# A change to a kernel

A Trainium2 kernel in raw Bass. Each change is traced through the code before it is run; then its result is given, and at the end why.

## The inputs

From the reference program:

~~~python
kernel_name = 'mk_vit_tower_postln_d1_tok_img768_r4_eac02f'
~~~

The reference program's inputs, by name, type and shape:

~~~text
x: float32 [16, 96, 96, 3]
L0_tok_W: float32 [768, 192]
L0_tok_b: float32 [192]
L0_attn_w_qkv: float32 [2304, 192]
L0_attn_w_out: float32 [192, 768]
L0_attn_b_out: float32 [192]
L0_attn_scale: float32 [12]
L0_ffn_Wr: float32 [192, 8]
L0_ffn_br: float32 [8]
L0_ffn_Wgu: float32 [8, 192, 384]
L0_ffn_bgu: float32 [8, 384]
L0_ffn_Wd: float32 [8, 192, 192]
L0_ffn_bd: float32 [8, 192]
~~~

## The kernel

This version passes the check below. Parts that the changes do not touch are left out, as marked.

~~~python
import math
import concourse.bass as bass
from concourse import mybir
from contextlib import ExitStack
D = 192
DA, DB = 128, 64
PD, NC = 768, 6
B, SEQ = 16, 36
T = B * SEQ
TH = T // 2
H, DH = 12, 64
NP = H // 2
E, FI = 8, 192
NPAIR = E // 2
NT = 3 * NPAIR
IMG = 3
GRP = IMG * SEQ
SIZES = [GRP] * (B // IMG) + [SEQ * (B % IMG)] * (B % IMG > 0)
GU_ORDER = [3, 0, 1, 2]
OFFS = [GRP * g for g in range(len(SIZES))]
NG = len(SIZES)
BANK = 512
HB = 4
NB = H // HB
LN_EPS, NORM_EPS = 1e-5, 1e-8
ALPHA, LIMIT = 1.702, 7.0
MASKED = -2.0 ** 126
C_TOKB, C_SCALE, C_BR, C_BGU, C_IOTA, C_WR, C_BD = 0, 2, 8, 16, 40, 48, 64
C_SMALL = C_BD + D
BOUT_ROW = 64
STG = 4
STGW = 768
XW = T + 2 * 128
TD = 96
ND = T // TD
def vit_layer(nc, xT, w_tok, w_qkv_a, w_qkv_b, w_out, w_gu_a, w_gu_b, w_down, small, out):
    f32, f32r, bf16, u32 = mybir.dt.float32, mybir.dt.float32r, mybir.dt.bfloat16, mybir.dt.uint32
    ALU = mybir.AluOpType
    ACT = mybir.ActivationFunctionType
    X = mybir.AxisListType.X
    ctx = ExitStack()
    with ctx:
        def sb(name, shape, dt=f32):
            return ctx.enter_context(nc.sbuf_tensor(name, shape, dt))
        def sem(name):
            return ctx.enter_context(nc.semaphore(name))
        def f(ap):
            return ap.bitcast(f32)
        reg_a = sb("reg_a", [128, 15696], f32r)
# ... lines 50 to 55 left out
        minus_r = sb("minus_r", [128, 128], f32r)
        fold_r = sb("fold_r", [128, 128], f32r)
        small_hi = sb("small_hi", [128, 16 + D], f32r)
        small_lo = sb("small_lo", [128, 16 + D], f32r)
        filler = sb("filler", [128, BANK], bf16)
        mask_l = sb("mask_l", [128, GRP], bf16)
        mask_r = sb("mask_r", [128, HB * GRP], bf16)
        xw = reg_a[:, 0:NC * 2 * XW].rearrange("p (s k n) -> p s k n", s=NC, k=2)
        V = reg_a[:, 0:NG * 2 * PD].rearrange("p (g k n) -> p g k n", g=NG, k=2)
        Q = reg_a[:, 9216:9216 + 2 * NP * GRP].rearrange("p (k m n) -> p k m n", k=2, m=NP)
        K = reg_a[:, 10512:10512 + 4 * NP * GRP].rearrange("p (k m a n) -> p k m a n", k=2, m=NP, a=2)
        PT = reg_a[:, 13104:13104 + 2 * H * GRP].rearrange("p (k n) -> p k n", k=2)
        acts = reg_a[:, 0:2 * NT * T].rearrange("p (a c k n) -> p a c k n", a=2, c=NT, k=2)
        wqkv = reg_b[:, 0:4 * 3 * PD].rearrange("p (s c k n) -> p s c k n", s=3, c=2, k=2)
        wgu = reg_b[:, :].rearrange("p (s c k n) -> p s c k n", s=NPAIR, c=2, k=2)
        wout = reg_c[:, 0:2 * NC * D].rearrange("p (s k c n) -> p s k c n", s=2, k=2, c=3)
        hT = reg_c[:, 2304:2304 + 3 * T].rearrange("p (k n) -> p k n", k=3)
        oT = reg_c[:, 4032:4032 + 2 * NP * GRP].rearrange("p (k m n) -> p k m n", k=2, m=NP)
        wd = reg_c[:, 0:2 * NT * D].rearrange("p (s k c n) -> p s k c n", s=4, k=2, c=3)
        stage = sb("stage", [128, STG, STGW])
        reg_q = sb("reg_q", [128, 12 * T])
        qk_raw = reg_q[:, :].rearrange("p (m n) -> p m n", m=12)
# ... lines 78 to 80 left out
        Pr = sb("Pr", [128, 2, H * GRP])
# ... lines 82 to 89 left out
        ident = sb("ident", [128, 128])
# ... lines 91 to 110 left out
        ps = ctx.enter_context(nc.psum_tensor("ps", [128, 8, BANK], f32))
        def halves(bank):
            return ps[:, bank:bank + 2, 0:TH]
        def two(ap):
            return ap.rearrange("p (a n) -> p a n", a=2)
        s_stage = [sem(f"s_stage{i}") for i in range(STG)]
        s_xst = [sem(f"s_xst{i}") for i in range(NC)]
        s_small = sem("s_small")
        s_out = [sem(f"s_out{i}") for i in range(2)]
        (s_filler, s_fill, s_sel, s_const, s_smprep, s_smhi, s_smlo, s_xhi, s_xlo, s_whi, s_wlo, s_w6lo, s_tok, s_hthi, s_htlo,
         s_qk, s_raw, s_sq, s_ssq, s_ssk, s_sshi, s_sslo, s_nsum, s_nsqrt, s_nln, s_r, s_v, s_vhi, s_vlo,
         s_qn, s_kn, s_kn0, s_klo0, s_eps0, s_rec0, s_r0, s_qhi, s_qlo, s_khi, s_klo, s_s, s_mx, s_sub, s_e, s_rinv, s_p, s_pt, s_pthi, s_ptlo, s_pv,
         s_ohi, s_olo, s_op, s_st, s_mv, s_ve, s_rstd, s_h1, s_ht1, s_h1hi, s_h1lo, s_rt, s_lg, s_top, s_ti,
         s_gap, s_egap, s_rs, s_p1, s_p2, s_sel2, s_w2, s_wt, s_wthi, s_wtlo, s_gu, s_g, s_sig, s_glu, s_wbc,
         s_glw, s_u, s_act, s_ahi, s_alo, s_dn, s_zst, s_zmv, s_zve, s_zrstd, s_res) = [
            sem(n) for n in (
                "s_filler s_fill s_sel s_const s_smprep s_smhi s_smlo s_xhi s_xlo s_whi s_wlo s_w6lo s_tok s_hthi s_htlo "
                "s_qk s_raw s_sq s_ssq s_ssk s_sshi s_sslo s_nsum s_nsqrt s_nln s_r s_v s_vhi s_vlo "
                "s_qn s_kn s_kn0 s_klo0 s_eps0 s_rec0 s_r0 s_qhi s_qlo s_khi s_klo s_s s_mx s_sub s_e s_rinv s_p s_pt s_pthi s_ptlo s_pv "
                "s_ohi s_olo s_op s_st s_mv s_ve s_rstd s_h1 s_ht1 s_h1hi s_h1lo s_rt s_lg s_top s_ti "
                "s_gap s_egap s_rs s_p1 s_p2 s_sel2 s_w2 s_wt s_wthi s_wtlo s_gu s_g s_sig s_glu s_wbc "
                "s_glw s_u s_act s_ahi s_alo s_dn s_zst s_zmv s_zve s_zrstd s_res").split()]
        pieces = []
        for c in range(NC):
            pieces.append(([(xT[c], 0, 128, 0, T), (w_tok[c], 0, 128, T, 256)], XW, xstage[:, c], xw[:, c]))
        def add_weight(loads, n, dst):
            pieces.append((loads, n, stage[:, (len(pieces) - NC) % STG, 0:n], dst))
        for s in range(3):
# ... lines 139 to 147 left out
        P_QKV, P_OUT = NC, NC + 6
        P_GU = P_OUT + 2
        P_DN = P_GU + 2 * NPAIR
# ... lines 151 to 153 left out
        def arrival(k):
            return (s_xst[k] if k < NC else s_stage[(k - NC) % STG]), arrived[k]
        def w_ready(k):
            return k - NC
# ... lines 158 to 160 left out
        def slot_read(use):
            n = uses.index(use)
            if n < 4:
                return None
            kind, j = uses[n - 4]
            return {"qk": s_raw, "sum": s_nsqrt, "v": s_vlo}[kind], j + 1
        def down_bank(j):
            return 3 + j if j < ND // 2 else j - ND // 2
        def gu_bank(a, c, u):
            return 6 + u if a == 1 and c % 2 and u < 2 else u
# ... lines 171 to 186 left out
                sp.wait_ge(s_out[i], 16 * (ND // 2))
        @block.gpsimd
        def _(pool):
            nc.gpsimd.memset(filler[:, :], 0.0).then_inc(s_filler, 1)
            for t, value in ((ident[:, :], 0.0), (fold_f, 0.0), (onehot_f, 0.0), (mask_lf, 0.0), (half[:, :], -0.5),
                             (euler[:, :], math.e)):
                nc.gpsimd.memset(t, value).then_inc(s_fill, 1)
            nc.gpsimd.memset(mask_rf, MASKED).then_inc(s_fill, 1)
            pool.wait_ge(s_fill, 7)
            nc.gpsimd.memset(f(K[64:128, :, :, 0]), 0.0).then_inc(s_fill, 1)
            pool.wait_ge(s_fill, 8)
            nc.gpsimd.memset(f(K[0:64, :, :, 1]), 0.0).then_inc(s_fill, 1)
            pool.wait_ge(s_fill, 9)
            def fill(ap, base, pattern, value, n):
                pool.wait_ge(s_sel, n)
                nc.gpsimd.affine_select(out=ap, in_=ap, compare_op=ALU.not_equal, fill=value, base=base,
                                        pattern=pattern, channel_multiplier=1).then_inc(s_sel, 1)
            nc.gpsimd.affine_select(out=ident[:, :], in_=ident[:, :], compare_op=ALU.not_equal, fill=1.0, base=0,
                                    pattern=[[-1, 128]], channel_multiplier=1).then_inc(s_sel, 1)
            fold3 = fold_f.rearrange("p (a n) -> p a n", a=2)
            fill(fold3, 0, [[0, 2], [-1, 64]], 1.0, 1)
            fill(fold3, -64, [[0, 2], [-1, 64]], 1.0, 2)
# ... lines 209 to 212 left out
            def w_lo(k):
                _, n, place, dst = pieces[k]
                pool.wait_ge(*arrival(k))
                pool.wait_ge(s_whi, w_ready(k) + 1)
                if P_GU + 2 <= k:
                    pool.wait_ge(s_v, NG)
                if P_DN <= k:
                    pool.wait_ge(s_op, NG)
                nc.gpsimd.tensor_tensor(dst[:, 1, :], place, f(dst[:, 0, :]), ALU.subtract).then_inc(s_wlo, 1)
            for k in range(P_QKV + 1, P_QKV + 6):
                w_lo(k)
            for m in range(7, 12):
                pool.wait_ge(s_sq, m + 1)
                if m > 7:
                    pool.wait_ge(s_ssk, m - 7)
                nc.gpsimd.tensor_tensor(ss[:, 1], ss[:, 1], sq[:, m % 2], ALU.add).then_inc(s_ssk, 1)
            for k in range(P_OUT, P_GU + 2):
                w_lo(k)
            def k_norm(g):
                n, o = SIZES[g], OFFS[g]
                kk = qk_raw[:, NP:2 * NP, o:o + n]
                if g == 1:
                    pool.wait_ge(s_r, 2)
                    pool.wait_ge(s_raw, 12)
                nc.gpsimd.tensor_tensor(kk, kk, rnorm[:, 1:2, o:o + n].to_broadcast([128, NP, n]),
                                        ALU.mult).then_inc(s_kn, 1)
            def k_lo(g):
                n, o = SIZES[g], OFFS[g]
                pool.wait_ge(s_kn, g)
                pool.wait_ge(s_khi, 2 * (g + 1))
                pool.wait_ge(s_s, g)
                for a in range(2):
                    r = slice(64 * a, 64 * a + 64)
                    if a == 1:
                        pool.wait_ge(s_klo, 2 * g - 1)
                    nc.gpsimd.tensor_tensor(K[r, 1, :, a, 0:n], qk_raw[r, NP:2 * NP, o:o + n], f(K[r, 0, :, a, 0:n]),
                                            ALU.subtract).then_inc(s_klo, 1)
                pool.wait_ge(s_klo, 2 * g)
            def probs(g):
                n = SIZES[g]
                pool.wait_ge(s_rinv, g + 1)
                pool.wait_ge(s_e, H * (g + 1))
                pp = Pr[0:n, g % 2, 0:H * n].rearrange("p (h j) -> p h j", h=H)
                nc.gpsimd.tensor_tensor(pp, pp, rinv[0:n, :].unsqueeze(2).to_broadcast([n, H, n]),
                                        ALU.mult).then_inc(s_p, 1)
            def root(g, n, ve, done):
                pool.wait_ge(ve, g + 1)
                nc.gpsimd.tensor_tensor(rstd[0:n, :], var_e[0:n, :], half[0:n, :], ALU.pow).then_inc(done, 1)
            def gap_exp(g):
                n = SIZES[g]
                pool.wait_ge(s_gap, g + 1)
                nc.gpsimd.tensor_tensor(rt[0:n, 3:4], euler[0:n, :], rt[0:n, 2:3], ALU.pow).then_inc(s_egap, 1)
            def expert(a, c):
                u = NT * a + c
                t = tmp[:, u % 4]
                pool.wait_ge(s_g, u + 1)
                pool.wait_ge(s_sig, u + 1)
                nc.gpsimd.tensor_tensor(t[:, 1], t[:, 0], t[:, 1], ALU.mult).then_inc(s_glu, 1)
                pool.wait_ge(s_wbc, u + 1)
                pool.wait_ge(s_glu, u + 1)
                nc.gpsimd.tensor_tensor(t[:, 1], t[:, 1], t[:, 2], ALU.mult).then_inc(s_glw, 1)
            for i in range(-1, 19):
                for c in {7: (1,), 8: (3,), 11: (7,), 14: (9,)}.get(i, ()):
                    expert(0, c)
                for c in {6: (3,)}.get(i, ()):
                    w_lo(P_GU + 2 + c)
                if 0 <= i < NG - 1:
                    k_lo(i + 1)
                for c in {18: (11,)}.get(i, ()):
                    expert(0, c)
                for c in {5: (1,)}.get(i, ()):
                    w_lo(P_GU + 2 + c)
                if 3 <= i < NG + 3:
                    gap_exp(i - 3)
                for c in {4: (0,), 5: (2,), 7: (4,)}.get(i, ()):
                    w_lo(P_GU + 2 + c)
                for c in {8: (4, 5), 10: (6,), 11: (8,), 14: (10,)}.get(i, ()):
# ... lines 290 to 308 left out
        def _(act):
            def w_hi(k):
                _, n, place, dst = pieces[k]
                act.wait_ge(*arrival(k))
                if k >= P_DN:
                    act.wait_ge(s_op, NG)
                elif k >= P_GU + 2:
                    act.wait_ge(s_v, NG)
                nc.scalar.activation(dst[:, 0, :], place, ACT.Copy).then_inc(s_xhi if k < NC else s_whi, 1)
            w_hi(0)
            act.wait_ge(s_small, 16)
            nc.scalar.activation(small_hi[:, :], sm[:, C_WR:C_SMALL], ACT.Copy).then_inc(s_smhi, 1)
            for c in range(1, NC):
                w_hi(c)
# ... lines 323 to 328 left out
            def root(t):
                act.wait_ge(s_nsum, t + 1)
                nc.scalar.activation(two(rnorm[:, t]), halves(slot["sum", t]), ACT.Sqrt).then_inc(s_nsqrt, 1)
            def ss_hi(t):
                act.wait_ge(s_ssk if t else s_ssq, 5)
                nc.scalar.activation(ss_r[:, t, 0], ss[:, t], ACT.Copy).then_inc(s_sshi, 1)
            act.wait_ge(s_const, 1)
            w_next = P_QKV + 2
            for m in range(12):
# ... lines 338 to 340 left out
                if m % 6 >= 3:
                    act.wait_ge(s_ssk if m >= 6 else s_ssq, m % 6 - 2)
                dst = ss[:, m // 6] if m % 6 == 0 else sq[:, m % 2]
                if m in (7, 8):
# ... lines 345 to 350 left out
            def v_hi(g):
                n = SIZES[g]
                act.wait_ge(s_v, g + 1)
                nc.scalar.activation(V[0:n, g, 0].rearrange("p (a n) -> p a n", a=2),
                                     ps[0:n, slot["v", g]:slot["v", g] + 2, 0:PD // 2], ACT.Copy).then_inc(s_vhi, 1)
            def norm_ln(t):
                act.wait_ge(s_nsqrt, t + 1)
                nc.scalar.activation(rnorm[:, t, GRP:T], rnorm[:, t, GRP:T], ACT.Ln, bias=small_eps[:, :]).then_inc(s_nln, 1)
            def norm_exp(t):
                act.wait_ge(s_nln, t + 1)
                nc.scalar.activation(rnorm[:, t, GRP:T], rnorm[:, t, GRP:T], ACT.Exp, scale=-0.5).then_inc(s_r, 1)
            def k_hi(g):
                n, o = SIZES[g], OFFS[g]
                if g == 0:
                    act.wait_ge(s_kn0, 1)
                else:
                    act.wait_ge(s_kn, g)
                    act.wait_ge(s_s, g)
                for a in range(2):
                    r = slice(64 * a, 64 * a + 64)
                    nc.scalar.activation(K[r, 0, :, a, 0:n], qk_raw[r, NP:2 * NP, o:o + n], ACT.Copy).then_inc(s_khi, 1)
            def q_hi(g):
                n, o = SIZES[g], OFFS[g]
                act.wait_ge(s_qn, g + 1)
                if g >= 1:
                    act.wait_ge(s_s, g)
                nc.scalar.activation(Q[:, 0, :, 0:n], qk_raw[:, 0:NP, o:o + n], ACT.Copy).then_inc(s_qhi, 1)
            def o_hi(g):
                n = SIZES[g]
                act.wait_ge(s_pv, g + 1)
                if g >= 1:
                    act.wait_ge(s_op, g)
                for a in range(2):
                    nc.scalar.activation(oT[64 * a:64 * a + 64, 0, :, 0:n].rearrange("p (b m) n -> p b m n", b=NB),
                                         ps[64 * a:64 * a + 64, 3:6, 0:HB * n].rearrange(
                                             "p b (m a n) -> p b m a n", m=2, a=2)[:, :, :, a], ACT.Copy)\
                        .then_inc(s_ohi, 1)
            def pt_hi(g):
                n = SIZES[g]
                act.wait_ge(s_pt, g + 1)
                if g >= 1:
                    act.wait_ge(s_pv, g)
                for b in range(NB):
                    nc.scalar.activation(PT[0:n, 0, b * HB * n:(b + 1) * HB * n], ps[0:n, 3 + b, 0:HB * n],
                                         ACT.Copy).then_inc(s_pthi, 1)
            def h1_hi(g):
                n, o = SIZES[g], OFFS[g]
                act.wait_ge(s_ht1, g + 1)
                nc.scalar.activation(h1T[:, 0:2, o:o + n], ps[:, 7, 0:2 * n].rearrange("p (k n) -> p k n", k=2),
                                     ACT.Copy).then_inc(s_h1hi, 1)
            def exps(g):
                n = SIZES[g]
                act.wait_ge(s_sub, g + 1)
                if g >= 1:
                    if g >= 2:
                        act.wait_ge(s_pt, g - 1)
                    act.wait_ge(s_rinv, g)
                for h in range(H):
                    nc.scalar.activation(Pr[0:n, g % 2, h * n:(h + 1) * n], ps[0:n, h // HB, (h % HB) * n:(h % HB + 1) * n],
                                         ACT.Exp, accum_out=psum_e[0:n, h:h + 1])\
                        .then_inc(s_e, 1)
            def w_hi_t(g):
                n, o = SIZES[g], OFFS[g]
                act.wait_ge(s_wt, g + 1)
                nc.scalar.activation(w2T[:, o:o + n], ps[0:40, 7, 256:256 + n], ACT.Copy).then_inc(s_wthi, 1)
            def expert(a, c):
                u = NT * a + c
                t = tmp[:, u % 4]
                act.wait_ge(s_g, u + 1)
                if u >= 4:
                    act.wait_ge(s_act, u - 3)
                nc.scalar.activation(t[:, 1], t[:, 0], ACT.Sigmoid, scale=ALPHA).then_inc(s_sig, 1)
                act.wait_ge(s_gu, 3 * u + 3)
                nc.scalar.activation(t[:, 2], ps[:, gu_bank(a, c, 2), 0:TH], ACT.Copy).then_inc(s_wbc, 1)
                if u >= 1:
                    act_hi(u - 1)
            def act_hi(u):
                act.wait_ge(s_act, u + 1)
                if u == NT:
                    act.wait_ge(s_pv, NG)
                nc.scalar.activation(acts[:, u // NT, u % NT, 0], tmp[:, u % 4, 4], ACT.Copy).then_inc(s_ahi, 1)
            def first_root(t):
                act.wait_ge(s_rec0, t + 1)
                nc.scalar.activation(rnorm[:, t, 0:GRP], rnorm[:, t, 0:GRP], ACT.Sqrt).then_inc(s_r0, 1)
            ss_hi(1)
            first_root(0)
            v_hi(0)
            v_hi(1)
            root(1)
            q_hi(0)
            first_root(1)
            v_hi(2)
            k_hi(0)
            v_hi(3)
            norm_ln(0)
            norm_ln(1)
            norm_exp(0)
            norm_exp(1)
            v_hi(4)
            v_hi(5)
            for i in range(0, 18):
                for c in {9: (3,), 13: (8,), 14: (10,)}.get(i, ()):
# ... lines 453 to 456 left out
                    exps(i - 1)
                for c in {7: (0,)}.get(i, ()):
                    expert(0, c)
                if 2 <= i < NG + 2:
                    o_hi(i - 2)
                for c in {8: (2,), 10: (5, 6), 17: (11,)}.get(i, ()):
                    expert(0, c)
                for c in {3: (0,), 5: (2, 3), 6: (4,), 8: (5,)}.get(i, ()):
                    w_hi(P_GU + 2 + c)
                if i < NG - 1:
                    k_hi(i + 1)
                if i < NG - 1:
                    q_hi(i + 1)
                for c in {9: (4,), 13: (9,)}.get(i, ()):
                    expert(0, c)
                if 4 <= i < NG + 4:
                    w_hi_t(i - 4)
                for c in {11: (7,)}.get(i, ()):
                    expert(0, c)
                if 1 <= i < NG + 1:
                    pt_hi(i - 1)
                if 3 <= i < NG + 3:
# ... lines 479 to 488 left out
        def _(dve):
            def x_lo(c):
                _, n, place, dst = pieces[c]
                dve.wait_ge(*arrival(c))
                dve.wait_ge(s_xhi if c < NC else s_whi, c + 1 if c < NC else 1)
                nc.vector.tensor_tensor(dst[:, 1, :], place, f(dst[:, 0, :]), ALU.subtract)\
                    .then_inc(s_xlo if c < NC else s_w6lo, 1)
            x_lo(0)
            dve.wait_ge(s_small, 16)
            nc.vector.reciprocal(inv_scale[:, :], sm[:, C_SCALE:C_SCALE + NP]).then_inc(s_smprep, 1)
            nc.vector.tensor_scalar_add(bup1[:, :], sm[:, C_BGU:C_BGU + 2 * NT].rearrange(
                "p (s u k) -> p s u k", s=NPAIR, u=2)[:, :, 1], 1.0).then_inc(s_smprep, 1)
            dve.wait_ge(s_smhi, 1)
            nc.vector.tensor_tensor(small_lo[:, :], sm[:, C_WR:C_SMALL], f(small_hi[:, :]),
                                    ALU.subtract).then_inc(s_smlo, 1)
            nc.vector.memset(small_eps[:, :], NORM_EPS)
            nc.vector.memset(w2[:, :], 0.0)
# ... lines 506 to 508 left out
            nc.vector.scalar_tensor_tensor(out=two(hT[:, 2]), in0=halves(4), scalar=sm[:, C_TOKB:C_TOKB + 1],
                                           in1=two(f(hT[:, 0])), op0=ALU.add, op1=ALU.subtract).then_inc(s_htlo, 1)
            dve.wait_ge(s_hthi, 2)
            up = slice(64, 128)
            nc.vector.scalar_tensor_tensor(out=two(hT[up, 1]), in0=ps[up, 6:8, 0:TH],
                                           scalar=sm[up, C_TOKB + 1:C_TOKB + 2], in1=two(f(hT[up, 1])),
                                           op0=ALU.add, op1=ALU.subtract).then_inc(s_htlo, 1)
            dve.wait_ge(s_sel, 7)
            nc.vector.tensor_copy(ident_r[:, :], ident[:, :])
# ... lines 518 to 522 left out
            def ss_lo(t):
                dve.wait_ge(s_sshi, t + 1)
                nc.vector.tensor_tensor(ss_r[:, t, 1], ss[:, t], f(ss_r[:, t, 0]), ALU.subtract).then_inc(s_sslo, 1)
            dve.wait_ge(s_smprep, 1)
            for m in range(12):
# ... lines 528 to 531 left out
                else:
                    nc.vector.tensor_copy(two(qk_raw[:, m]), halves(slot["qk", m])).then_inc(s_raw, 1)
                if 1 <= m < NP:
                    if m > 1:
# ... lines 536 to 540 left out
            def v_lo(g):
                n = SIZES[g]
                dve.wait_ge(s_vhi, g + 1)
                nc.vector.tensor_tensor(V[0:n, g, 1].rearrange("p (a n) -> p a n", a=2),
                                        ps[0:n, slot["v", g]:slot["v", g] + 2, 0:PD // 2],
                                        f(V[0:n, g, 0]).rearrange("p (a n) -> p a n", a=2),
                                        ALU.subtract).then_inc(s_vlo, 1)
            def q_norm(g):
                n, o = SIZES[g], OFFS[g]
                qq = qk_raw[:, 0:NP, o:o + n]
                if g == 0:
                    dve.wait_ge(s_r0, 1)
                    dve.wait_ge(s_raw, NP)
                elif g == 1:
                    dve.wait_ge(s_r, 1)
                nc.vector.tensor_tensor(qq, qq, rnorm[:, 0:1, o:o + n].to_broadcast([128, NP, n]),
                                        ALU.mult).then_inc(s_qn, 1)
            def q_split(g):
                n, o = SIZES[g], OFFS[g]
                qq = qk_raw[:, 0:NP, o:o + n]
                dve.wait_ge(s_qhi, g + 1)
                nc.vector.tensor_tensor(Q[:, 1, :, 0:n], qq, f(Q[:, 0, :, 0:n]),
                                        ALU.subtract).then_inc(s_qlo, 1)
            def row_max(g):
                n = SIZES[g]
                dve.wait_ge(s_s, g + 1)
                nc.vector.reduce_max(mx_r[0:n, :], ps[0:n, 0:NB, 0:HB * n].rearrange("p b (h j) -> p b h j", h=HB),
                                     X).then_inc(s_mx, 1)
            def sum_recip(g):
                n = SIZES[g]
                dve.wait_ge(s_e, H * (g + 1))
                if g >= 1:
                    dve.wait_ge(s_p, g)
                nc.vector.reciprocal(rinv[0:n, :], psum_e[0:n, :]).then_inc(s_rinv, 1)
            def o_lo(g):
                n = SIZES[g]
                for a in range(2):
                    dve.wait_ge(s_ohi, 2 * (g + 1))
                    r = slice(64 * a, 64 * a + 64)
                    nc.vector.tensor_tensor(oT[r, 1, :, 0:n].rearrange("p (b m) n -> p b m n", b=NB),
                                            ps[r, 3:6, 0:HB * n].rearrange("p b (m a n) -> p b m a n", m=2, a=2)[:, :, :, a],
                                            f(oT[r, 0, :, 0:n]).rearrange("p (b m) n -> p b m n", b=NB),
                                            ALU.subtract).then_inc(s_olo, 1)
            def pt_lo(g):
                n = SIZES[g]
                for b in range(NB):
                    dve.wait_ge(s_pthi, NB * g + b + 1)
                    cols = slice(b * HB * n, (b + 1) * HB * n)
                    nc.vector.tensor_tensor(PT[0:n, 1, cols], ps[0:n, 3 + b, 0:HB * n], f(PT[0:n, 0, cols]),
                                            ALU.subtract).then_inc(s_ptlo, 1)
            def h1_lo(g):
                n, o = SIZES[g], OFFS[g]
                dve.wait_ge(s_h1hi, g + 1)
                nc.vector.tensor_tensor(h1T[:, 2, o:o + n], ps[:, 7, 0:n], f(h1T[:, 0, o:o + n]),
                                        ALU.subtract).then_inc(s_h1lo, 1)
                nc.vector.tensor_tensor(h1T[up, 1, o:o + n], ps[up, 7, n:2 * n], f(h1T[up, 1, o:o + n]),
                                        ALU.subtract).then_inc(s_h1lo, 1)
            def w_lo_t(g):
                n, o = SIZES[g], OFFS[g]
                dve.wait_ge(s_wthi, g + 1)
                nc.vector.tensor_tensor(w2T[32:40, o:o + n], ps[32:40, 7, 256:256 + n], f(w2T[32:40, o:o + n]),
                                        ALU.subtract).then_inc(s_wtlo, 1)
            def statistics(g, src, st_done, mv_done, ve_done):
                n = src.shape[0]
                nc.vector.bn_stats(stats[0:n, :], src).then_inc(st_done, 1)
                dve.wait_ge(st_done, g + 1)
                nc.vector.bn_aggr(mv[0:n, :], stats[0:n, :]).then_inc(mv_done, 1)
                dve.wait_ge(mv_done, g + 1)
                nc.vector.tensor_scalar_add(var_e[0:n, :], mv[0:n, 1:2], LN_EPS).then_inc(ve_done, 1)
            def ln1_stats(g):
                n = SIZES[g]
                dve.wait_ge(s_op, g + 1)
                if g >= 1:
                    dve.wait_ge(s_h1, 2 * g)
                statistics(g, ps[0:n, 6, 0:D], s_st, s_mv, s_ve)
            def ln1(g):
                n = SIZES[g]
                dve.wait_ge(s_rstd, g + 1)
                if g >= 2:
                    dve.wait_ge(s_ht1, g - 1)
                for dst, src in ((slice(0, D), slice(0, D)), (slice(D, 256), slice(DA, D))):
                    nc.vector.tensor_scalar(h1[0:n, g % 2, dst], ps[0:n, 6, src], mv[0:n, 0:1], rstd[0:n, 0:1],
                                            ALU.subtract, ALU.mult).then_inc(s_h1, 1)
            def router_top(g):
                n = SIZES[g]
                dve.wait_ge(s_rt, g + 1)
                nc.vector.tensor_tensor(lg[0:n, :], ps[0:n, 7, 384:392], sm[0:n, C_BR:C_BR + 8],
                                        ALU.add).then_inc(s_lg, 1)
                dve.wait_ge(s_lg, g + 1)
                nc.vector.max(top[0:n, :], lg[0:n, :]).then_inc(s_top, 1)
                dve.wait_ge(s_top, g + 1)
                nc.vector.tensor_tensor(rt[0:n, 2:3], top[0:n, 1:2], top[0:n, 0:1], ALU.subtract).then_inc(s_gap, 1)
                nc.vector.max_index(top_i[0:n, :], top[0:n, :], lg[0:n, :]).then_inc(s_ti, 1)
                dve.wait_ge(s_ti, 3 * g + 1)
                nc.vector.tensor_copy(rt[0:n, 0:2], top_i[0:n, 0:2]).then_inc(s_ti, 1)
# ... lines 636 to 655 left out
            def expert_in(a, c):
                u = NT * a + c
                s, k = divmod(c, 3)
                t = tmp[:, u % 4]
                cg = C_BGU + 6 * s + k
                dve.wait_ge(s_gu, 3 * u + 1)
                if u >= 4:
                    dve.wait_ge(s_alo, u - 3)
                nc.vector.tensor_scalar(t[:, 0], ps[:, gu_bank(a, c, 0), 0:TH], sm[:, cg:cg + 1], LIMIT,
                                        ALU.add, ALU.min).then_inc(s_g, 1)
                dve.wait_ge(s_gu, 3 * u + 2)
                nc.vector.tensor_scalar(t[:, 3], ps[:, gu_bank(a, c, 1), 0:TH], bup1[:, c:c + 1], LIMIT + 1,
                                        ALU.add, ALU.min).then_inc(s_u, 1)
                if u >= 1:
                    expert_act(u - 1)
                if u >= 2:
                    expert_lo(u - 2)
            def expert_act(u):
                t = tmp[:, u % 4]
                dve.wait_ge(s_glw, u + 1)
                dve.wait_ge(s_u, u + 1)
                nc.vector.scalar_tensor_tensor(out=t[:, 4], in0=t[:, 3], scalar=1.0 - LIMIT, in1=t[:, 1],
                                               op0=ALU.max, op1=ALU.mult).then_inc(s_act, 1)
            def expert_lo(u):
                dve.wait_ge(s_ahi, u + 1)
                a, c = divmod(u, NT)
                nc.vector.tensor_tensor(acts[:, a, c, 1], tmp[:, u % 4, 4], f(acts[:, a, c, 0]),
                                        ALU.subtract).then_inc(s_alo, 1)
            def ln2(j):
                tile = ps[0:TD, down_bank(j), 0:D]
                dve.wait_ge(s_dn, j + 1)
                statistics(j, tile, s_zst, s_zmv, s_zve)
                dve.wait_ge(s_zrstd, j + 1)
                if j >= 2:
                    dve.wait_ge(s_out[j % 2], 16 * (j // 2))
                nc.vector.tensor_scalar(res[0:TD, j % 2, :], tile, mv[0:TD, 0:1], rstd[0:TD, 0:1],
                                        ALU.subtract, ALU.mult).then_inc(s_res, 1)
            def first_norm(t):
                dve.wait_ge(s_nsqrt, t + 1)
                nc.vector.tensor_scalar_add(rnorm[:, t, 0:GRP], rnorm[:, t, 0:GRP], NORM_EPS).then_inc(s_eps0, 1)
                dve.wait_ge(s_eps0, t + 1)
                nc.vector.reciprocal(rnorm[:, t, 0:GRP], rnorm[:, t, 0:GRP]).then_inc(s_rec0, 1)
            def first_k():
                kk = qk_raw[:, NP:2 * NP, 0:GRP]
                dve.wait_ge(s_r0, 2)
                dve.wait_ge(s_raw, 12)
                nc.vector.tensor_tensor(kk, kk, rnorm[:, 1:2, 0:GRP].to_broadcast([128, NP, GRP]),
                                        ALU.mult).then_inc(s_kn0, 1)
            def first_k_lo():
                for a in range(2):
                    dve.wait_ge(s_khi, a + 1)
                    r = slice(64 * a, 64 * a + 64)
                    nc.vector.tensor_tensor(K[r, 1, :, a, 0:GRP], qk_raw[r, NP:2 * NP, 0:GRP], f(K[r, 0, :, a, 0:GRP]),
                                            ALU.subtract).then_inc(s_klo0, 1)
            first_norm(0)
            q_norm(0)
            v_lo(0)
            v_lo(1)
            first_norm(1)
            first_k()
            v_lo(2)
            q_split(0)
            first_k_lo()
            for g in range(3, NG):
                v_lo(g)
            for i in range(-2, 14):
                for c in {12: (7, 8)}.get(i, ()):
                    expert_in(0, c)
                if 0 <= i < NG:
                    row_max(i)
                for c in {12: (9, 10)}.get(i, ()):
                    expert_in(0, c)
# ... lines 728 to 736 left out
                    pt_lo(i - 1)
                for c in {8: (3,)}.get(i, ()):
                    expert_in(0, c)
                if 3 <= i < NG + 3:
                    h1_lo(i - 3)
                for c in {13: (11,)}.get(i, ()):
                    expert_in(0, c)
                if 3 <= i < NG + 3:
                    router_top(i - 3)
                if 0 <= i < NG - 1:
                    q_split(i + 1)
                for c in {6: (0,), 8: (4,)}.get(i, ()):
                    expert_in(0, c)
                if i < NG - 3:
                    q_norm(i + 3)
                if 2 <= i < NG + 2:
                    ln1_stats(i - 2)
                for c in {7: (2,)}.get(i, ()):
                    expert_in(0, c)
                if 3 <= i < NG + 3:
# ... lines 757 to 771 left out
        def _(pe):
            mm = nc.tensor.matmul
            def keep_warm(n):
                for _ in range(n):
                    mm(ps[:, 3, :], filler[:, 0:128], filler[:, :], start=True, stop=True)
            pe.wait_ge(s_filler, 1)
            keep_warm(14)
            for c in range(NC):
                pe.wait_ge(s_xlo, c + 1)
                hi, lo = xw[:, c, 0], xw[:, c, 1]
                for t in range(2):
                    for wx, px in ((hi, hi), (hi, lo), (lo, hi)):
                        for a in range(2):
                            last = mm(ps[:, 4 + 2 * t + a, 0:TH], wx[:, T + 128 * t:T + 128 * t + 128],
                                      px[:, TH * a:TH * a + TH], start=(c == 0 and wx is hi and px is hi),
                                      stop=(c == NC - 1 and wx is lo))
                    last.then_inc(s_tok, 1)
            def wide(bank, w_a, w_b, x, a, first=False):
                cols = slice(TH * a, TH * a + TH)
                out_ap = ps[:, bank, 0:TH]
# ... lines 792 to 800 left out
            def norm_sum(t):
                pe.wait_ge(s_const, 1)
                pe.wait_ge(s_sslo, t + 1)
                pe.wait_ge(*slot_read(("sum", t)))
                for a in range(2):
                    for k in range(2):
                        last = mm(ps[:, slot["sum", t] + a, 0:TH], fold_r[:, :], ss_r[:, t, k, TH * a:TH * a + TH],
                                  start=(k == 0), stop=(k == 1))
                last.then_inc(s_nsum, 1)
            keep_warm(6)
            pe.wait_ge(s_hthi, 1)
            for m in range(12):
# ... lines 813 to 819 left out
                for a in range(2):
                    last = wide(slot["qk", m] + a, lambda k: wqkv[:, s, 0, k, cols],
                                lambda k: wqkv[:, s, 1, k, cols], hT, a, m == 0 and a == 0)
                last.then_inc(s_qk, 1)
                if m == 10:
                    norm_sum(0)
            def v_proj(g):
                n, o = SIZES[g], OFFS[g]
                if g == 0:
                    pe.wait_ge(s_wlo, w_ready(P_QKV + 5))
                pe.wait_ge(*slot_read(("v", g)))
                tok = slice(o, o + n)
                for a in range(2):
                    cols = slice(PD // 2 * a, PD // 2 * (a + 1))
                    out_ap = ps[0:n, slot["v", g] + a, 0:PD // 2]
                    mm(out_ap, hT[:, 0, tok], wqkv[:, 2, 0, 0, cols], start=True, stop=False)
                    mm(out_ap, hT[:, 0, tok], wqkv[:, 2, 0, 1, cols], start=False, stop=False)
                    mm(out_ap, hT[:, 2, tok], wqkv[:, 2, 0, 0, cols], start=False, stop=False)
                    mm(out_ap, hT[:, 1, tok], wqkv[:, 2, 1, 0, cols], start=False, stop=False)
                    last = mm(out_ap, hT[:, 1, tok], wqkv[:, 2, 1, 1, cols], start=False, stop=True)
                last.then_inc(s_v, 1)
            for g in range(3):
                v_proj(g)
            norm_sum(1)
            v_proj(3)
            def scores(g):
                n = SIZES[g]
                pe.wait_ge(s_qlo, g + 1)
                if g == 0:
                    pe.wait_ge(s_klo0, 2)
                    pe.wait_ge(s_nsqrt, 2)
                else:
                    pe.wait_ge(s_klo, 2 * g)
                for b in range(NB):
                    if g == 0 and b == 2:
                        pe.wait_ge(s_vlo, 4)
                    if g >= 1:
                        pe.wait_ge(s_e, H * (g - 1) + HB * (b + 1))
                    mm(ps[0:n, b, 0:HB * n], mask_l[:, 0:n],
                       mask_r[:, :].rearrange("p (h j) -> p h j", h=HB)[:, :, 0:n], start=True, stop=False,
                       skip_group_check=True)
                    for j in range(2):
                        m = 2 * b + j
                        for qp, kp in ((0, 0), (0, 1), (1, 0)):
                            last = mm(ps[0:n, b, 2 * n * j:2 * n * (j + 1)], Q[:, qp, m, 0:n], K[:, kp, m, :, 0:n],
                                      start=False, stop=False, skip_group_check=True)
                last.then_inc(s_s, 1)
            def subtract_max(g):
                n = SIZES[g]
                pe.wait_ge(s_mx, g + 1)
                for b in range(NB):
                    last = mm(ps[0:n, b, 0:HB * n], minus_r[0:n, 0:n],
                              mx_r[0:n, HB * b:HB * b + HB].unsqueeze(2).to_broadcast([n, HB, n]),
                              start=False, stop=True, skip_group_check=True)
                last.then_inc(s_sub, 1)
            def p_transpose(g):
                n = SIZES[g]
                if g == 0:
                    pe.wait_ge(s_vlo, NG)
                if g >= 1:
                    pe.wait_ge(s_olo, 2 * g)
                keep_warm(3)
                pe.wait_ge(s_p, g + 1)
                for h in range(H):
                    last = nc.tensor.transpose(ps[0:n, 3 + h // HB, (h % HB) * n:(h % HB + 1) * n],
                                               Pr[0:n, g % 2, h * n:(h + 1) * n], ident[0:n, 0:n])
                last.then_inc(s_pt, 1)
            def weighted(g):
                n = SIZES[g]
                for p in range(NP):
                    b = p // 2
                    pe.wait_ge(s_ptlo, NB * g + b + 1)
                    pe.wait_ge(s_vlo, g + 1)
                    out_ap = ps[:, 3 + b, (p % 2) * 2 * n:(p % 2 + 1) * 2 * n]
                    for vp, pp in ((0, 0), (0, 1), (1, 0)):
                        last = mm(out_ap, V[0:n, g, vp, 128 * p:128 * p + 128], PT[0:n, pp, 2 * p * n:2 * (p + 1) * n],
                                  start=(vp == 0 and pp == 0), stop=(vp == 1))
                last.then_inc(s_pv, 1)
            def project(g):
                n, o = SIZES[g], OFFS[g]
# ... lines 900 to 910 left out
                mm(ps[0:n, 6, 0:D], pick, small_lo[:, 16:16 + D], start=False, stop=False)
                residual(ps[0:n, 6], hT, tok, True).then_inc(s_op, 1)
            def residual(bank, x, tok, stop):
                mm(bank[:, 0:DA], x[:, 0, tok], ident_r[:, :], start=False, stop=False)
                mm(bank[:, 0:DA], x[:, 2, tok], ident_r[:, :], start=False, stop=False)
                return mm(bank[:, DA:D], x[:, 1, tok], fold_r[:, 0:DB], start=False, stop=stop)
            def h1_transpose(g):
                n = SIZES[g]
                pe.wait_ge(s_h1, 2 * (g + 1))
                if g >= 1:
                    pe.wait_ge(s_wtlo, g)
                for k in range(2):
                    last = nc.tensor.transpose(ps[:, 7, k * n:(k + 1) * n], h1[0:n, g % 2, 128 * k:128 * k + 128],
                                               ident[0:n, 0:n])
                last.then_inc(s_ht1, 1)
            def logits(g):
                n, o = SIZES[g], OFFS[g]
# ... lines 928 to 936 left out
            def w_transpose(g):
                n = SIZES[g]
                pe.wait_ge(s_w2, 2 * (g + 1))
                nc.tensor.transpose(ps[0:40, 7, 256:256 + n], w2[0:n, :], ident[0:n, 0:n]).then_inc(s_wt, 1)
            def expert(a, c):
                n = NT * a + c
                s, k = divmod(c, 3)
                if n == 0:
                    pe.wait_ge(s_e, H * NG)
                if c == 0:
                    pe.wait_ge(s_wtlo, 3 if a == 0 else NG)
                if a == 0:
                    pe.wait_ge(s_wlo, w_ready(P_GU + 2 * GU_ORDER.index(s) + 1))
                for u in range(3):
                    back = 2 if u < 2 and n >= NT + 2 else 1
                    if n == NT + 1 and u < 2:
                        pe.wait_ge(s_h1, 2 * NG)
                    elif n >= back:
                        pe.wait_ge((s_g, s_u, s_wbc)[u], n - back + 1)
                    bank = gu_bank(a, c, u)
                    if u < 2:
                        cols = slice(384 * u + 128 * k, 384 * u + 128 * k + 128)
                        last = wide(bank, lambda j: wgu[:, s, 0, j, cols], lambda j: wgu[:, s, 1, j, cols], h1T, a)
                    else:
                        first = 256 * s + (0, 128, 64)[k]
                        w = onehot[:, :, :].rearrange("p e n -> p (e n)")[:, first:first + 128]
                        last = mm(ps[:, bank, 0:TH], w, w2T[:, TH * a:TH * a + TH], start=True, stop=True)
                    last.then_inc(s_gu, 1)
            def down_bias(j):
                tok = slice(TD * j, TD * j + TD)
                bank = ps[0:TD, down_bank(j)]
                mm(bank[:, 0:D], w2T[:, tok], small_hi[0:40, 16:16 + D], start=True, stop=False)
                mm(bank[:, 0:D], w2T[:, tok], small_lo[0:40, 16:16 + D], start=False, stop=False)
                residual(bank, h1T, tok, False)
            def down(j, c):
                a, jj = divmod(j, ND // 2)
                tok = slice(TD * jj, TD * jj + TD)
                pe.wait_ge(s_alo, NT * a + c + 1)
                pe.wait_ge(s_wlo, w_ready(P_DN + c // 3))
                for ap_, wp in ((0, 0), (0, 1), (1, 0)):
                    last = mm(ps[0:TD, down_bank(j), 0:D], acts[:, a, c, ap_, tok], wd[:, c // 3, wp, c % 3],
                              start=False, stop=(c == NT - 1 and ap_ == 1))
                return last
# ... lines 980 to 1030 left out
def kernel(x, L0_tok_W, L0_tok_b, L0_attn_w_qkv, L0_attn_w_out, L0_attn_b_out, L0_attn_scale, L0_ffn_Wr, L0_ffn_br,
# ... lines 1032 to 1035 left out
    def arr(a):
        return np.asarray(a)
# ... lines 1038 to 1044 left out
    def tiles(a):
        lead = a.shape[0]
        a = a.reshape(lead, NPAIR, 2, 2, FI)
        full = a[..., :DA].transpose(0, 1, 3, 2, 4).reshape(lead, NPAIR, 2, 2 * DA)
        rest = a[..., DA:].transpose(0, 1, 3, 2, 4).reshape(lead, NPAIR, 2, 2 * DB)
        return np.concatenate([full, rest], axis=3).reshape(lead, NPAIR, 6 * 128)
# ... lines 1051 to 1071 left out
    for name, a in ins.items():
        arrays[name] = np.ascontiguousarray(a)
        aps.append(nc.dram_tensor(name, a.shape, mybir.dt.float32, kind="ExternalInput").ap())
    out = nc.dram_tensor("out", (T, D), mybir.dt.float32, kind="ExternalOutput").ap()
# ... lines 1076 to 1079 left out
~~~

## The check

Each version is built for the chip and then run in the instruction-level simulator with its race detector on. The run must end, and the outputs must be finite and agree with the reference within bounds. A version can fail by a data race, a semaphore race, a deadlock, NaN or inf, wrong values, a read of memory that it has not written, or a refusal by the build. The simulator fills memory that was never written with NaN and refuses most reads of bytes that still belong to an earlier tile.

## Change 1, to the kernel above

~~~diff
--- before.py
+++ after.py
@@ -22,6 +22,8 @@
 BANK = 512
 HB = 4
 NB = H // HB
+PLACE = [0, 2, 4, 6, 1, 3, 5, 7, 8, 10, 9, 11]
+ISSUE = [8, 10, 1, 0, 3, 2, 5, 4, 7, 6, 9, 11]
 LN_EPS, NORM_EPS = 1e-5, 1e-8
 ALPHA, LIMIT = 1.702, 7.0
 MASKED = -2.0 ** 126
@@ -62,8 +64,6 @@
         mask_r = sb("mask_r", [128, HB * GRP], bf16)
         xw = reg_a[:, 0:NC * 2 * XW].rearrange("p (s k n) -> p s k n", s=NC, k=2)
         V = reg_a[:, 0:NG * 2 * PD].rearrange("p (g k n) -> p g k n", g=NG, k=2)
-        Q = reg_a[:, 9216:9216 + 2 * NP * GRP].rearrange("p (k m n) -> p k m n", k=2, m=NP)
-        K = reg_a[:, 10512:10512 + 4 * NP * GRP].rearrange("p (k m a n) -> p k m a n", k=2, m=NP, a=2)
         PT = reg_a[:, 13104:13104 + 2 * H * GRP].rearrange("p (k n) -> p k n", k=2)
         acts = reg_a[:, 0:2 * NT * T].rearrange("p (a c k n) -> p a c k n", a=2, c=NT, k=2)
         wqkv = reg_b[:, 0:4 * 3 * PD].rearrange("p (s c k n) -> p s c k n", s=3, c=2, k=2)
@@ -119,14 +119,14 @@
         s_out = [sem(f"s_out{i}") for i in range(2)]
         (s_filler, s_fill, s_sel, s_const, s_smprep, s_smhi, s_smlo, s_xhi, s_xlo, s_whi, s_wlo, s_w6lo, s_tok, s_hthi, s_htlo,
          s_qk, s_raw, s_sq, s_ssq, s_ssk, s_sshi, s_sslo, s_nsum, s_nsqrt, s_nln, s_r, s_v, s_vhi, s_vlo,
-         s_qn, s_kn, s_kn0, s_klo0, s_eps0, s_rec0, s_r0, s_qhi, s_qlo, s_khi, s_klo, s_s, s_mx, s_sub, s_e, s_rinv, s_p, s_pt, s_pthi, s_ptlo, s_pv,
+         s_qn, s_kn, s_kn0, s_eps0, s_rec0, s_r0, s_even, s_s, s_mx, s_sub, s_e, s_rinv, s_p, s_pt, s_pthi, s_ptlo, s_pv,
          s_ohi, s_olo, s_op, s_st, s_mv, s_ve, s_rstd, s_h1, s_ht1, s_h1hi, s_h1lo, s_rt, s_lg, s_top, s_ti,
          s_gap, s_egap, s_rs, s_p1, s_p2, s_sel2, s_w2, s_wt, s_wthi, s_wtlo, s_gu, s_g, s_sig, s_glu, s_wbc,
          s_glw, s_u, s_act, s_ahi, s_alo, s_dn, s_zst, s_zmv, s_zve, s_zrstd, s_res) = [
             sem(n) for n in (
                 "s_filler s_fill s_sel s_const s_smprep s_smhi s_smlo s_xhi s_xlo s_whi s_wlo s_w6lo s_tok s_hthi s_htlo "
                 "s_qk s_raw s_sq s_ssq s_ssk s_sshi s_sslo s_nsum s_nsqrt s_nln s_r s_v s_vhi s_vlo "
-                "s_qn s_kn s_kn0 s_klo0 s_eps0 s_rec0 s_r0 s_qhi s_qlo s_khi s_klo s_s s_mx s_sub s_e s_rinv s_p s_pt s_pthi s_ptlo s_pv "
+                "s_qn s_kn s_kn0 s_eps0 s_rec0 s_r0 s_even s_s s_mx s_sub s_e s_rinv s_p s_pt s_pthi s_ptlo s_pv "
                 "s_ohi s_olo s_op s_st s_mv s_ve s_rstd s_h1 s_ht1 s_h1hi s_h1lo s_rt s_lg s_top s_ti "
                 "s_gap s_egap s_rs s_p1 s_p2 s_sel2 s_w2 s_wt s_wthi s_wtlo s_gu s_g s_sig s_glu s_wbc "
                 "s_glw s_u s_act s_ahi s_alo s_dn s_zst s_zmv s_zve s_zrstd s_res").split()]
@@ -193,10 +193,6 @@
                 nc.gpsimd.memset(t, value).then_inc(s_fill, 1)
             nc.gpsimd.memset(mask_rf, MASKED).then_inc(s_fill, 1)
             pool.wait_ge(s_fill, 7)
-            nc.gpsimd.memset(f(K[64:128, :, :, 0]), 0.0).then_inc(s_fill, 1)
-            pool.wait_ge(s_fill, 8)
-            nc.gpsimd.memset(f(K[0:64, :, :, 1]), 0.0).then_inc(s_fill, 1)
-            pool.wait_ge(s_fill, 9)
             def fill(ap, base, pattern, value, n):
                 pool.wait_ge(s_sel, n)
                 nc.gpsimd.affine_select(out=ap, in_=ap, compare_op=ALU.not_equal, fill=value, base=base,
@@ -236,18 +232,6 @@
                     pool.wait_ge(s_raw, 12)
                 nc.gpsimd.tensor_tensor(kk, kk, rnorm[:, 1:2, o:o + n].to_broadcast([128, NP, n]),
                                         ALU.mult).then_inc(s_kn, 1)
-            def k_lo(g):
-                n, o = SIZES[g], OFFS[g]
-                pool.wait_ge(s_kn, g)
-                pool.wait_ge(s_khi, 2 * (g + 1))
-                pool.wait_ge(s_s, g)
-                for a in range(2):
-                    r = slice(64 * a, 64 * a + 64)
-                    if a == 1:
-                        pool.wait_ge(s_klo, 2 * g - 1)
-                    nc.gpsimd.tensor_tensor(K[r, 1, :, a, 0:n], qk_raw[r, NP:2 * NP, o:o + n], f(K[r, 0, :, a, 0:n]),
-                                            ALU.subtract).then_inc(s_klo, 1)
-                pool.wait_ge(s_klo, 2 * g)
             def probs(g):
                 n = SIZES[g]
                 pool.wait_ge(s_rinv, g + 1)
@@ -276,8 +260,6 @@
                     expert(0, c)
                 for c in {6: (3,)}.get(i, ()):
                     w_lo(P_GU + 2 + c)
-                if 0 <= i < NG - 1:
-                    k_lo(i + 1)
                 for c in {18: (11,)}.get(i, ()):
                     expert(0, c)
                 for c in {5: (1,)}.get(i, ()):
@@ -359,22 +341,6 @@
             def norm_exp(t):
                 act.wait_ge(s_nln, t + 1)
                 nc.scalar.activation(rnorm[:, t, GRP:T], rnorm[:, t, GRP:T], ACT.Exp, scale=-0.5).then_inc(s_r, 1)
-            def k_hi(g):
-                n, o = SIZES[g], OFFS[g]
-                if g == 0:
-                    act.wait_ge(s_kn0, 1)
-                else:
-                    act.wait_ge(s_kn, g)
-                    act.wait_ge(s_s, g)
-                for a in range(2):
-                    r = slice(64 * a, 64 * a + 64)
-                    nc.scalar.activation(K[r, 0, :, a, 0:n], qk_raw[r, NP:2 * NP, o:o + n], ACT.Copy).then_inc(s_khi, 1)
-            def q_hi(g):
-                n, o = SIZES[g], OFFS[g]
-                act.wait_ge(s_qn, g + 1)
-                if g >= 1:
-                    act.wait_ge(s_s, g)
-                nc.scalar.activation(Q[:, 0, :, 0:n], qk_raw[:, 0:NP, o:o + n], ACT.Copy).then_inc(s_qhi, 1)
             def o_hi(g):
                 n = SIZES[g]
                 act.wait_ge(s_pv, g + 1)
@@ -437,10 +403,8 @@
             v_hi(0)
             v_hi(1)
             root(1)
-            q_hi(0)
             first_root(1)
             v_hi(2)
-            k_hi(0)
             v_hi(3)
             norm_ln(0)
             norm_ln(1)
@@ -463,10 +427,6 @@
                     expert(0, c)
                 for c in {3: (0,), 5: (2, 3), 6: (4,), 8: (5,)}.get(i, ()):
                     w_hi(P_GU + 2 + c)
-                if i < NG - 1:
-                    k_hi(i + 1)
-                if i < NG - 1:
-                    q_hi(i + 1)
                 for c in {9: (4,), 13: (9,)}.get(i, ()):
                     expert(0, c)
                 if 4 <= i < NG + 4:
@@ -555,12 +515,6 @@
                     dve.wait_ge(s_r, 1)
                 nc.vector.tensor_tensor(qq, qq, rnorm[:, 0:1, o:o + n].to_broadcast([128, NP, n]),
                                         ALU.mult).then_inc(s_qn, 1)
-            def q_split(g):
-                n, o = SIZES[g], OFFS[g]
-                qq = qk_raw[:, 0:NP, o:o + n]
-                dve.wait_ge(s_qhi, g + 1)
-                nc.vector.tensor_tensor(Q[:, 1, :, 0:n], qq, f(Q[:, 0, :, 0:n]),
-                                        ALU.subtract).then_inc(s_qlo, 1)
             def row_max(g):
                 n = SIZES[g]
                 dve.wait_ge(s_s, g + 1)
@@ -701,12 +655,6 @@
                 dve.wait_ge(s_raw, 12)
                 nc.vector.tensor_tensor(kk, kk, rnorm[:, 1:2, 0:GRP].to_broadcast([128, NP, GRP]),
                                         ALU.mult).then_inc(s_kn0, 1)
-            def first_k_lo():
-                for a in range(2):
-                    dve.wait_ge(s_khi, a + 1)
-                    r = slice(64 * a, 64 * a + 64)
-                    nc.vector.tensor_tensor(K[r, 1, :, a, 0:GRP], qk_raw[r, NP:2 * NP, 0:GRP], f(K[r, 0, :, a, 0:GRP]),
-                                            ALU.subtract).then_inc(s_klo0, 1)
             first_norm(0)
             q_norm(0)
             v_lo(0)
@@ -714,8 +662,6 @@
             first_norm(1)
             first_k()
             v_lo(2)
-            q_split(0)
-            first_k_lo()
             for g in range(3, NG):
                 v_lo(g)
             for i in range(-2, 14):
@@ -743,8 +689,6 @@
                     expert_in(0, c)
                 if 3 <= i < NG + 3:
                     router_top(i - 3)
-                if 0 <= i < NG - 1:
-                    q_split(i + 1)
                 for c in {6: (0,), 8: (4,)}.get(i, ()):
                     expert_in(0, c)
                 if i < NG - 3:
@@ -844,12 +788,9 @@
             v_proj(3)
             def scores(g):
                 n = SIZES[g]
-                pe.wait_ge(s_qlo, g + 1)
+                o = OFFS[g]
                 if g == 0:
-                    pe.wait_ge(s_klo0, 2)
                     pe.wait_ge(s_nsqrt, 2)
-                else:
-                    pe.wait_ge(s_klo, 2 * g)
                 for b in range(NB):
                     if g == 0 and b == 2:
                         pe.wait_ge(s_vlo, 4)
@@ -858,11 +799,20 @@
                     mm(ps[0:n, b, 0:HB * n], mask_l[:, 0:n],
                        mask_r[:, :].rearrange("p (h j) -> p h j", h=HB)[:, :, 0:n], start=True, stop=False,
                        skip_group_check=True)
-                    for j in range(2):
-                        m = 2 * b + j
-                        for qp, kp in ((0, 0), (0, 1), (1, 0)):
-                            last = mm(ps[0:n, b, 2 * n * j:2 * n * (j + 1)], Q[:, qp, m, 0:n], K[:, kp, m, :, 0:n],
-                                      start=False, stop=False, skip_group_check=True)
+                pe.wait_ge(s_qn, g + 1)
+                if g == 0:
+                    pe.wait_ge(s_kn0, 1)
+                else:
+                    pe.wait_ge(s_kn, g)
+                for h in ISSUE:
+                    b, j = divmod(PLACE.index(h), HB)
+                    if h == 9:
+                        pe.wait_ge(s_even, g + 1)
+                    r = slice(64 * (h % 2), 64 * (h % 2) + 64)
+                    last = mm(ps[0:n, b, j * n:(j + 1) * n], qk_raw[r, h // 2, o:o + n], qk_raw[r, NP + h // 2, o:o + n],
+                              start=False, stop=False, skip_group_check=True)
+                    if h == 10:
+                        last.then_inc(s_even, 1)
                 last.then_inc(s_s, 1)
             def subtract_max(g):
                 n = SIZES[g]
@@ -881,8 +831,9 @@
                 keep_warm(3)
                 pe.wait_ge(s_p, g + 1)
                 for h in range(H):
+                    j = PLACE.index(h)
                     last = nc.tensor.transpose(ps[0:n, 3 + h // HB, (h % HB) * n:(h % HB + 1) * n],
-                                               Pr[0:n, g % 2, h * n:(h + 1) * n], ident[0:n, 0:n])
+                                               Pr[0:n, g % 2, j * n:(j + 1) * n], ident[0:n, 0:n])
                 last.then_inc(s_pt, 1)
             def weighted(g):
                 n = SIZES[g]
~~~

### Trace

**Step 1. Inventory, in diff order.**
- Constants: `PLACE` (head per score position) and `ISSUE` (order of score matmuls) are new.
- Views: `Q` and `K` in `reg_a` go. `V`, `PT` and `acts` stay.
- Semaphores: `s_klo0 s_qhi s_qlo s_khi s_klo` go, `s_even` comes, in both lists.
- Pool: two memsets of `K` with `s_fill` waits 8 and 9, and `k_lo` with its call, go.
- ACT: `k_hi`, `q_hi` and their calls go.
- DVE: `q_split`, `first_k_lo` and their calls go.
- PE `scores`: all three mask matmuls first, then twelve per-head matmuls directly on fp32 `qk_raw`, with a self wait on `s_even`.
- PE `p_transpose`: the source column becomes `PLACE.index(h)`.

**Step 2. Names and counts.** The target tuple and the string both read `s_qn s_kn s_kn0 s_eps0 s_rec0 s_r0 s_even s_s`, in the same order, so the unpacking matches. `s_fill` gets six increments from the loop and one from `mask_rf`, so `pool.wait_ge(s_fill, 7)` is met. No printed wait asks for 8 or 9. The zeroing of `K` was needed only because `K` was padded per pair; nothing printed reads it now.

**Step 3. Which head lies where.** `SIZES` is [108]*5+[36], NG=6. `PLACE` puts heads 0,2,4,6 in bank 0, heads 1,3,5,7 in bank 1, and 8,10,9,11 in bank 2. `ISSUE` contains each of 0..11 once. First trip: h=8, `PLACE.index(8)`=8, `divmod(8,4)`=(2,0), columns 0:108. Middle: h=2, position 1, bank 0, columns 108:216. Last: h=11, position 11, bank 2, columns 324:432, under 512. Every position is covered.

The operands are `qk_raw[r, h//2, ...]` and `qk_raw[r, NP+h//2, ...]`, with r=0:64 for even heads and 64:128 for odd ones. The old `K` held its pair in the same halves (`K[r, 0, :, a]` from `qk_raw[r, ...]`), so head 2m+a is the same product.

**Step 4. Does the permutation come undone?** `row_max`, `minus_r`/`mx_r`, `exps`, `psum_e`, `rinv` and `probs` all index by position alone, and the mask block is the same for all heads. `p_transpose` reads `Pr[..., j*n:(j+1)*n]` with j=`PLACE.index(h)` and writes at h. For h=1, j=4, the first block of bank 1. For h=9, j=10. `weighted` then finds natural order in `PT`. Values agree.

**Step 5. Row tiles on one bank.** An even head contracts over partitions 0:64, an odd head over 64:128. The Trainium skill's PSUM page says TensorE writes from different row tiles of one tiling mode into one bank and quadrant collide. Bank 0 gets only even heads and bank 1 only odd ones. Bank 2 gets 8 and 10, then 9 and 11. Before h=9 stands `pe.wait_ge(s_even, g + 1)`, and the increment hangs on the matmul of h=10. At g=0 the value is 1; at g=3, 4; at g=5, 6. Can head 8 still be running? The TensorE page states that matmuls complete in program order, so 10 finished means 8 finished. The increment is on the engine instruction itself, issued ten places earlier than the wait, so it cannot block itself. Neighbours: the mask matmuls contract over all 128 partitions and so share rows with either tile; `subtract_max` comes after `s_mx`, which follows `s_s` on head 11. In-order completion lets that one `s_s` stand for all heads.

**Step 6. Accumulation bits.** Each mask matmul has `start=True` over columns 0:HB*n, clearing the bank's bits in the written quadrants and setting its own columns. All three precede any head, and every head uses `start=False`, so each adds onto the mask. For n=36 the quadrants are the same for mask and heads. No second start falls in the banks.

**Step 7. Operands.** `reg_q` is allocated with the default f32; both matmul sides are f32, at partition starts 0 or 64, which the skill lists as legal row positions. K=64, M=n≤108, N=n≤108, output fp32 in one bank. The mask being bf16 matters only for its own instruction. Plain fp32 replaces three split products, so precision does not fall. Nothing now needs an f32r producer here.

**Step 8. Who writes `qk_raw` before the read?** Queries of group g: `q_norm(g)` increments `s_qn`, giving g+1; PE waits `s_qn, g+1`. Keys: group 0 from `first_k` with `s_kn0`, others from `k_norm(g)` bringing `s_kn` to g; PE waits `s_kn, g`. Trip g=0: 1 and 1. g=3: 4 and 3. g=5: 6 and 5. Later norms touch other columns: `q_norm(i+3)` writes group i+3 while an earlier group may be read. Could another view of `reg_q` be written early? Those lines are left out (78 to 80). If `tmp` lies there, its first write follows `s_gu`, after PE waited `s_e, H*NG`, hence after scores(5).

**Step 9. Earlier start of the mask matmuls.** At g=0 these no longer wait for the splits. The remaining waits are `s_nsqrt, 2` for banks 0 and 1, and `s_vlo, 4` before bank 2. The old waits might have been the real guard. The `slot` table is partly unseen; with four bank pairs used in PE order, qk0..10, sum0, qk11, v0, v1, v2, sum1, v3 gives sum1 pair 0 and v3 pair 1. The reader of sum1 is `root(1)`, which increments `s_nsqrt` to 2; the readers of v3 are `v_hi(3)` and then `v_lo(3)`, which makes `s_vlo` 4. Under that layout the kept waits are exact guards. qk11 was in pair 0 too, and `slot_read(("sum",1))` demands `s_raw` 12.

For g≥1 each mask waits `s_e, H*(g-1)+HB*(b+1)`: at g=1 values 4, 8, 12. Exponentials run in position order, so bank b is read out by then. Its `row_max` is earlier through `s_mx` and `s_sub`.

**Step 10. Waits lost with the removed blocks.** ACT lost waits on `s_kn0`, `s_kn`, `s_s`, `s_qn`. `exps` keeps `s_sub`, `s_pt`, `s_rinv`; `pt_hi` keeps `s_pv`; `v_hi` keeps `s_v`. `small_eps` is memset by DVE without an increment, but `first_root(0)` still waits `s_rec0`, from a later DVE instruction. Pool lost `s_kn`, `s_khi`, `s_s`, `s_klo` and the `s_fill` waits 8 and 9; `probs` keeps `s_rinv` and `s_e`, and `w_lo` keeps its region waits. DVE lost `s_qhi` and `s_khi`; `row_max` rewriting `mx_r` still waits `s_s, g+1`, which PE issues after reading the older maxima. `acts` over `PT` still waits `s_pv, NG`.

**Step 11. Deadlock.** The new PE waits on `s_qn`, `s_kn`, `s_kn0` were formerly implied by the split semaphores, and the mask waits came after those. All cross-engine demands are a subset of the old; `s_even` is satisfied by earlier PE work. No cycle forms.

**Step 12. Weighing.** No fault is found. The riskiest new access is head 9's write to bank 2 from the upper row tile after 8 and 10 from the lower; `pe.wait_ge(s_even, g + 1)` closes it. Remaining doubt lies in unseen views of `reg_q` and the slot layout. The forecast is that it passes.

Verdict before the run: it passes the check (chance of passing: 84 in 100).

### Result

The version passed the check. It also gave the right result on a Trainium2 chip.

## Why change 1 passed

A near version failed with a data race:

~~~text
PsumBankConflict: PSUM bank conflict (core 0): PE WRITE(ps) and the earlier PE WRITE(ps) both use PSUM bank 2, partitions 0-31, and nothing orders them: the earlier instruction is PE instruction #285 and engine PE is only synchronized with PE instructions through #260. PSUM collision: two Tensor Engine matmuls from different row tiles (stationary operands at SBUF partitions 0 and 64, tiling mode 64x128) write the same PSUM bank quadrant (partitions 0-107 and 0-107) without ordering. The PE array runs different row tiles of one tiling mode concurrently; on trn2 this is NRT error 1004 (PSUM_COLLISION) at 4 or more fp32 columns per matmul and silently wrong sums at 1-2 columns.
[cut]
~~~

From that version to this one:

~~~diff
--- before.py
+++ after.py
@@ -120,5 +120,5 @@
         (s_filler, s_fill, s_sel, s_const, s_smprep, s_smhi, s_smlo, s_xhi, s_xlo, s_whi, s_wlo, s_w6lo, s_tok, s_hthi, s_htlo,
          s_qk, s_raw, s_sq, s_ssq, s_ssk, s_sshi, s_sslo, s_nsum, s_nsqrt, s_nln, s_r, s_v, s_vhi, s_vlo,
-         s_qn, s_kn, s_kn0, s_eps0, s_rec0, s_r0, s_s, s_mx, s_sub, s_e, s_rinv, s_p, s_pt, s_pthi, s_ptlo, s_pv,
+         s_qn, s_kn, s_kn0, s_eps0, s_rec0, s_r0, s_even, s_s, s_mx, s_sub, s_e, s_rinv, s_p, s_pt, s_pthi, s_ptlo, s_pv,
          s_ohi, s_olo, s_op, s_st, s_mv, s_ve, s_rstd, s_h1, s_ht1, s_h1hi, s_h1lo, s_rt, s_lg, s_top, s_ti,
          s_gap, s_egap, s_rs, s_p1, s_p2, s_sel2, s_w2, s_wt, s_wthi, s_wtlo, s_gu, s_g, s_sig, s_glu, s_wbc,
@@ -127,5 +127,5 @@
                 "s_filler s_fill s_sel s_const s_smprep s_smhi s_smlo s_xhi s_xlo s_whi s_wlo s_w6lo s_tok s_hthi s_htlo "
                 "s_qk s_raw s_sq s_ssq s_ssk s_sshi s_sslo s_nsum s_nsqrt s_nln s_r s_v s_vhi s_vlo "
-                "s_qn s_kn s_kn0 s_eps0 s_rec0 s_r0 s_s s_mx s_sub s_e s_rinv s_p s_pt s_pthi s_ptlo s_pv "
+                "s_qn s_kn s_kn0 s_eps0 s_rec0 s_r0 s_even s_s s_mx s_sub s_e s_rinv s_p s_pt s_pthi s_ptlo s_pv "
                 "s_ohi s_olo s_op s_st s_mv s_ve s_rstd s_h1 s_ht1 s_h1hi s_h1lo s_rt s_lg s_top s_ti "
                 "s_gap s_egap s_rs s_p1 s_p2 s_sel2 s_w2 s_wt s_wthi s_wtlo s_gu s_g s_sig s_glu s_wbc "
@@ -807,7 +807,11 @@
                 for h in ISSUE:
                     b, j = divmod(PLACE.index(h), HB)
+                    if h == 9:
+                        pe.wait_ge(s_even, g + 1)
                     r = slice(64 * (h % 2), 64 * (h % 2) + 64)
                     last = mm(ps[0:n, b, j * n:(j + 1) * n], qk_raw[r, h // 2, o:o + n], qk_raw[r, NP + h // 2, o:o + n],
                               start=False, stop=False, skip_group_check=True)
+                    if h == 10:
+                        last.then_inc(s_even, 1)
                 last.then_inc(s_s, 1)
             def subtract_max(g):
~~~

The easiest break is PSUM bank 2, the only score bank whose heads come from both row tiles. `PLACE` puts 8, 10, 9, 11 there: the even heads use `qk_raw` partitions 0:64, the odd ones 64:128. The rule comes from the PSUM skill page and the message: matmuls from different row tiles of one tiling mode may not write one bank and quadrant without ordering. Queue order does not supply it.

The differing lines do. `if h == 10: last.then_inc(s_even, 1)` marks the later even head, and `if h == 9: pe.wait_ge(s_even, g + 1)` holds the first odd head. Each group adds one, so the count reaches g + 1. Matmuls complete in program order (TensorE skill page), so head 10's completion covers head 8. Head 11 follows head 9 in the same row tile.

Without those lines, the near version failed on bank 2, with stationary operands at partitions 0 and 64. PE was synchronized only through #260, while the earlier write was #285. The message names no heads; the later write is likely head 9 and the earlier one head 8 or 10. Bank 0 gets only even heads, bank 1 only odd ones. The mask matmuls take all 128 rows, and both runs are consistent with those needing no extra wait. This version also gave the right result on the chip.

The trace in hindsight. The forecast was right. Step 5 decided it, finding the mixed bank and the wait that orders it. One of its counts is false: "issued ten places earlier than the wait". In `ISSUE`, head 10 has index 1 and head 9 index 10, so it is nine places earlier, with eight head matmuls between; the conclusion stands. Step 9 rested on a guessed `slot` layout and step 8 on unseen views of `reg_q`. The pass shows no fault from either, but does not confirm the guessed layout.

To carry over. When full-array matmuls are replaced by half-contraction ones at partitions 0 and 64, list which row tile writes each PSUM bank, and require a completion wait or an explicit drain at each switch between row tiles of one tiling mode within one bank and quadrant.
